# A change to a kernel

A Trainium2 kernel in raw Bass. Each change is traced through the code before it is run; then its result is given, and at the end why.

## The inputs

From the reference program:

~~~python
kernel_name = 'mk_recurrent_d1_jaxref_r4_9406a7'
_drawn_inputs = setup_inputs
def setup_inputs(seed: int=0):
    np.random.seed(seed)
    _w = jnp.asarray
    def _L0_attn_setup():
        import jax, jax.numpy as jnp
        import numpy as np
        import math
        EMBED_DIM = 256
        NUM_HEADS = 16
        HEAD_DIM = EMBED_DIM // NUM_HEADS
        key = jax.random.key(seed)
        ks = jax.random.split(key, 5)
        B, S, D = (2, 512, EMBED_DIM)
        s = 1.0 / math.sqrt(D)
        x = jax.random.normal(ks[0], (B, S, D), dtype=jnp.float32)
        W_qkv = jax.random.normal(ks[1], (3 * D, D), dtype=jnp.float32) * s
        b_qkv = jax.random.normal(ks[2], (3 * D,), dtype=jnp.float32) * 0.01
        W_out = jax.random.normal(ks[3], (D, D), dtype=jnp.float32) * s
        b_out = jax.random.normal(ks[4], (D,), dtype=jnp.float32) * 0.01
        return {'x': x, 'W_qkv': W_qkv, 'b_qkv': b_qkv, 'W_out': W_out, 'b_out': b_out}
    _L0_attn_in = _L0_attn_setup()
    def _L0_ffn_setup():
        import jax, jax.numpy as jnp
        import numpy as np
        B, S, H = (2, 1024, 256)
        I = 128
        E = 8
        TOPK = 2
        NGROUP = 2
        TOPK_GROUP = 1
        ROUTED_SCALE = 1.0
        def _silu(x):
            return x * jax.nn.sigmoid(x)
        key = jax.random.key(seed)
        ks = jax.random.split(key, 9)
        def w(k, shape, s=0.05):
            return jax.random.normal(k, shape, dtype=jnp.float32) * s
        return {'hidden_states': jax.random.normal(ks[0], (B, S, H), dtype=jnp.float32), 'router_weight': w(ks[1], (E, H)), 'correction_bias': w(ks[2], (E,)), 'w_gate': w(ks[3], (E, H, I)), 'w_up': w(ks[4], (E, H, I)), 'w_down': w(ks[5], (E, I, H)), 'sw_gate': w(ks[6], (H, I)), 'sw_up': w(ks[7], (H, I)), 'sw_down': w(ks[8], (I, H))}
    _L0_ffn_in = _L0_ffn_setup()
    _d = {'L0_attn_x': _L0_attn_in['x'], 'L0_attn_W_qkv': _L0_attn_in['W_qkv'], 'L0_attn_b_qkv': _L0_attn_in['b_qkv'], 'L0_attn_W_out': _L0_attn_in['W_out'], 'L0_attn_b_out': _L0_attn_in['b_out'], 'L0_ffn_router_weight': _L0_ffn_in['router_weight'], 'L0_ffn_correction_bias': _L0_ffn_in['correction_bias'], 'L0_ffn_w_gate': _L0_ffn_in['w_gate'], 'L0_ffn_w_up': _L0_ffn_in['w_up'], 'L0_ffn_w_down': _L0_ffn_in['w_down'], 'L0_ffn_sw_gate': _L0_ffn_in['sw_gate'], 'L0_ffn_sw_up': _L0_ffn_in['sw_up'], 'L0_ffn_sw_down': _L0_ffn_in['sw_down']}
    _x0 = _d['L0_attn_x']
    _d['L0_attn_x'] = jax.random.normal(jax.random.fold_in(jax.random.key(seed), 1), (4, 2048, 256), dtype=_x0.dtype)
    del _x0
    return _d
def setup_inputs(seed=0):
    import zlib
    import numpy as np
    out = dict(_drawn_inputs(seed))
    spreads = {}
    factors = {'L0_attn_b_qkv': 35.608,
     'L0_attn_b_out': 44.359,
     'L0_ffn_correction_bias': 14.972,
     'L0_ffn_router_weight': 3.602}
    for name, (base, spread) in spreads.items():
        noise = np.random.default_rng([zlib.crc32(name.encode()), seed]).standard_normal(out[name].shape)
        drawn = base * np.exp(spread * noise) if base else spread * noise
        out[name] = jnp.asarray(drawn.astype(out[name].dtype))
    for name, factor in factors.items():
        out[name] = (out[name] * factor).astype(out[name].dtype)
    return out
~~~

## The kernel

This version passes the check below. Parts that the changes do not touch are left out, as marked.

~~~python
import collections
import itertools
from contextlib import ExitStack
import numpy as np
import concourse.bass as bass
from concourse import mybir
ALU = mybir.AluOpType
ACT = mybir.ActivationFunctionType
AX = mybir.AxisListType
RMAX = bass.bass_isa.ReduceOp.max
F32 = mybir.dt.float32
BF16 = mybir.dt.bfloat16
# ... lines 13 to 15 left out
P = 128
B, S, D = 4, 2048, 256
H, HD = 16, 16
E, I = 8, 128
NE = E + 1
BH = B * H
DC = D // P
TB = 512
NBLK = B * S // TB
BPB = S // TB
TT = TB // P
# ... lines 27 to 62 left out
SCORE = QS * QS * HD ** 0.5
SLOPE_AT, POS_AT = 2.0 ** 15, 2.0 ** 5
SHIFT_AT_Q, SHIFT_AT_K = 2.0 ** 8, 2.0 ** 12
# ... lines 66 to 71 left out
    for _ in range(3):
# ... lines 73 to 78 left out
    for _ in range(3):
# ... lines 80 to 112 left out
    chunks, steps, at = [], [], {}
# ... lines 114 to 149 left out
def constants():
# ... lines 151 to 178 left out
    turn = np.ones((P, 1), np.float32)
# ... lines 180 to 188 left out
    return {
# ... lines 190 to 202 left out
        "spread": as_bf16(np.tile(np.ascontiguousarray(np.transpose(head_of, (2, 1, 0))).reshape(1, H, DC * P), (3, 1, 1))).reshape(3 * H, DC * P),
# ... lines 204 to 214 left out
class Room:
    def __init__(self, nc, ctx, tag, keep):
        self.nc, self.ctx, self.tag, self.held = nc, ctx, tag, keep["held"]
    def sb(self, name, shape, dt=F32):
        return self.ctx.enter_context(self.nc.sbuf_tensor(f"{name}_{self.tag}", shape, dt))
    def ps(self, name, shape, dt=F32):
        return self.ctx.enter_context(self.nc.psum_tensor(f"{name}_{self.tag}", shape, dt))
    def sem(self, name):
        handle = self.nc.alloc_semaphore(name=f"{name}_{self.tag}")
        self.held.append(handle)
        return handle
class Steps:
    def __init__(self, engine, sem, per):
        self.engine, self.sem, self.per = engine, sem, per
    def begin(self, turn):
        self.turn, self.k = turn, 0
    def __call__(self, ins):
        self.k += 1
        ins.then_inc(self.sem, 1)
        self.engine.wait_ge(self.sem, self.turn * self.per + self.k)
    def end(self):
        assert self.k == self.per, (self.k, self.per)
def tokens_stage(nc, a, keep):
    gate_all = keep["gate_all"]
    with ExitStack() as ctx:
        r = Room(nc, ctx, "tok", keep)
        ident = keep["ident"]
# ... lines 242 to 258 left out
        scale = r.sb("scale", [P, 4])
# ... lines 260 to 283 left out
        stat, logits = keep["stat"], keep["logits"]
# ... lines 285 to 288 left out
        AHEAD = 5
# ... lines 290 to 292 left out
        loaded = r.sem("loaded")
# ... lines 294 to 299 left out
        turned = r.sem("turned")
# ... lines 301 to 306 left out
        biased = r.sem("biased")
# ... lines 308 to 311 left out
        scaled = r.sem("scaled")
# ... lines 313 to 356 left out
        block_rows = lambda rows, j: rows[j * TB:(j + 1) * TB, :].rearrange("(t p) d -> p t d", p=P)
        with nc.Block() as block:
            @block.sync
            def _(sp):
# ... lines 361 to 388 left out
                def store_xn(j):
                    sp.wait_ge(xn_ready, j + 1)
                    sp.dma_start(block_rows(keep["xn"], j), x[:, j % 2]).then_inc(xn_stored[j % 2], 16)
# ... lines 392 to 407 left out
                with nc.allow_non_contiguous_dma(reason="512 biases, once"):
                    for group, sem in ((first_loads, raw_in), (loads, loaded)):
# ... lines 410 to 443 left out
            def _(pe):
                def turn(j):
                    pe.wait_ge(xn_ready, j + 1)
                    if j > 0:
                        pe.wait_ge(xT_low, j)
                    for c in range(DC):
                        for t in range(TT):
                            mm = pe.transpose(T[:, c, t * P:(t + 1) * P], x[:, j % 2, t, c * P:(c + 1) * P], ident[:])
                    mm.then_inc(turned, 1)
# ... lines 453 to 513 left out
                for j in range(NBLK):
# ... lines 515 to 521 left out
                    if j == 0:
                        pe.wait_ge(w_high, 3)
                        pe.wait_ge(w_low, 3)
                        pe.wait_ge(loaded, ALL_LOADED)
# ... lines 526 to 531 left out
            def _(pool):
                def top_of(n, lo, hi):
                    nc.gpsimd.partition_all_reduce(power[:, lo:hi], peak[:, lo:hi], P, RMAX).then_inc(topped, 1)
                pool.wait_ge(peaked, 1)
                top_of(0, 0, 3)
                for j in range(NBLK):
                    if j == SCALE_AT:
                        pool.wait_ge(peaked_e, 1)
                        top_of(1, 3, 4)
                    for k, m in enumerate(ORDER):
                        pool.wait_ge(part1, 4 * j + k + 1)
                        nc.gpsimd.tensor_tensor(parts[:, k, 1, :], qk[:, m, :], parts[:, k, 0, :],
                                                ALU.subtract).then_inc(part2, 1)
            @block.scalar
            def _(act):
                def high(n, dst, src):
                    nc.scalar.activation(dst, src, ACT.Copy, scale=scale[:, n:n + 1]).then_inc(w_high, 1)
# ... lines 549 to 556 left out
                def high_experts(k):
                    c, n = PIECES[k]
                    act.wait_ge(scaled, 2)
# ... lines 560 to 574 left out
                def take_logits(j):
                    act.wait_ge(logit_mm, j + 1)
                    nc.scalar.activation(logits[:, j * TT:(j + 1) * TT, :].rearrange("p t e -> p (t e)"), GU[:, 3, 0:TT * E],
                                         ACT.Copy, scale=undo[:, 1:2]).then_inc(logit_out, 1)
                def take_xT(j):
                    act.wait_ge(turned, j + 1)
                    if j > 1:
                        act.wait_ge(gu_mm, j - 1)
                    for c in range(DC):
                        nc.scalar.activation(xT[:, j % 2, 0, c, :], T[:, c, :], ACT.Copy, scale=XS).then_inc(xT_high, 1)
                def gated(j):
# ... lines 586 to 588 left out
                    nc.scalar.activation(hid[:], shared_at(j)[:, 0, :], ACT.Silu, scale=undo[:, 2:3]).then_inc(silu, 1)
# ... lines 590 to 597 left out
                def shift_of(j):
# ... lines 599 to 601 left out
                    nc.scalar.activation(shift[HALF:HALF + H, :], GU[HALF:HALF + H, 2, :], ACT.Identity, bias=lift[HALF:HALF + H, :],
                                         scale=SHIFT_AT_Q / SCORE).then_inc(shift_ready, 1)
# ... lines 604 to 615 left out
                act.wait_ge(scaled, 1)
# ... lines 617 to 651 left out
            def _(dve):
                v = nc.vector
                ln = Steps(dve, ln_step, 3)
                once = Steps(dve, r.sem("dve_once"), 7)
# ... lines 656 to 659 left out
                def scales(lo, hi, n):
# ... lines 661 to 670 left out
                    last.then_inc(scaled, 1)
# ... lines 672 to 697 left out
                def ln_apply(j):
                    dve.wait_ge(std_ready, j + 1)
                    if j > 1:
                        dve.wait_ge(turned, j - 1)
# ... lines 702 to 729 left out
                def gated(j):
# ... lines 731 to 752 left out
                dve.wait_ge(loaded, ALL_LOADED)
                v.tensor_scalar(b_qk[:], b_qk[:], QS, None, ALU.mult).then_inc(biased, 1)
                dve.wait_ge(biased, 1)
# ... lines 756 to 805 left out
def invert(dve, v, keep, b):
    recip, sums, parts, least, most = keep["recip"], keep["sums_in"], keep["recip_parts"], keep["least"], keep["most"]
    at = Steps(dve, keep["inverted"], 6)
# ... lines 809 to 832 left out
def attend_stage(nc, a, keep):
    CHUNKS, STEPS, AT = plan()
    NC, NS = len(CHUNKS), len(STEPS)
# ... lines 836 to 866 left out
    gate_all = keep["gate_all"]
# ... lines 868 to 874 left out
    with ExitStack() as ctx:
        r = Room(nc, ctx, "att", keep)
        Q, V_raw, decay, turn, ident = (keep[n] for n in ("Q", "V_raw", "decay", "turn", "ident"))
# ... lines 878 to 881 left out
        sums, recip, recip_parts = keep["sums_in"], keep["recip"], keep["recip_parts"]
        least, most = keep["least"], keep["most"]
# ... lines 884 to 886 left out
        within = keep["within"]
# ... lines 888 to 916 left out
        score = keep["logits"][:]
# ... lines 918 to 945 left out
        sums_in = r.sem("sums_in")
# ... lines 947 to 963 left out
        per_token = lambda t: t.unsqueeze(1).broadcast_to([P, NT, E])
        per_choice = lambda t: t.unsqueeze(2).broadcast_to([P, NT, E])
        route_loads = [(limit, a["limit"]), (lower[:], a["lower"]), (starts[:], a["starts"]), (lane[:], a["lane"]), (lanes[:], a["lanes"]),
                       (places[:], a["places"]), (tile_of[:], a["tile_of"]),
                       (later[:].bitcast(U16), a["later"]), (every[:].bitcast(U16), a["every"]),
                       (b_c[:], a["correction_bias"].rearrange("(o n) -> o n", o=1).broadcast_to([P, E]))]
# ... lines 970 to 976 left out
        with nc.Block() as block:
            @block.sync
            def _(sp):
                def load_sums(b):
# ... lines 981 to 984 left out
                    sp.dma_start(sums[:], keep["sums"][(b + 1) * H:(b + 2) * H, :].rearrange("h (e c) -> (h e) c", c=D)).then_inc(sums_in, 16)
# ... lines 986 to 1001 left out
                    if b > 0 and h == SIDE_FROM + 1:
                        store_recips(b - 1)
                    if n + 2 < BH:
                        sp.wait_ge(v_in, n + 1)
                        load_v(sp, keep, n + 2)
                        sp.wait_ge(scored, NC * b + FIRST_CHUNK[h + 1])
                        load_head(sp, keep, n + 2)
                sp.wait_ge(recip_out, 48 * (B - 1))
                for n in range(2):
# ... lines 1011 to 1016 stand in the diff
                sp.wait_ge(o_out[0], 128 * (BH // 2))
                sp.wait_ge(o_out[1], 128 * (BH // 2 - 1))
            @block.gpsimd
            def _(pool):
                index = lambda ap: bass.IndirectOffsetOnAxis(ap=ap, axis=0)
                def load_tile(i):
                    if i > 2:
                        pool.wait_ge(ff_down, i - 2)
# ... lines 1025 to 1052 left out
            @block.tensor
            def _(pe):
                def scores(b, c):
# ... lines 1056 to 1063 left out
                    for turn in itertools.zip_longest(*todo):
                        for bank, piece in enumerate(turn):
# ... lines 1066 to 1163 left out
            def _(act):
                def gate_tanh(i):
                    act.wait_ge(ff_gu, 2 * i + 2)
                    if i > 0:
                        act.wait_ge(ff_half, i)
                    nc.scalar.activation(th[:], F[:, 0:TILE_IN], ACT.Tanh, scale=halve[:, 0:1]).then_inc(ff_tanh, 1)
                for b in range(B):
                    for c, chunk in enumerate(CHUNKS):
                        act.wait_ge(scored, NC * b + c + 1)
                        done = FREED[NS * b + chunk.step]
                        home, side = PLACE[NS * b + chunk.step]
                        if c == STEPS[chunk.step].chunks[0] and done > 0:
                            act.wait_ge(pv, done)
                        start = chunk.runs[0][1]
                        nc.scalar.activation(probs[home][:, side + chunk.base:side + chunk.base + chunk.width],
                                             SC[:, (NC * b + c) % SLOTS, start:start + chunk.width], ACT.Exp, scale=1 / SCORE).then_inc(expd, 1)
                        for i in ff_due("tanh", NC * b + c):
                            gate_tanh(i)
            @block.vector
            def _(dve):
# ... lines 1184 to 1186 left out
                def turn_k(n):
                    dve.wait_ge(stacks_in[n % 2], 64 * (n // 2 + 1))
                    v.tensor_scalar(K[n % 2][1][:], K[n % 2][0][:], turn[:], None, ALU.mult).then_inc(k_turned, 1)
# ... lines 1190 to 1208 left out
                def reciprocals(b):
                    dve.wait_ge(sums_in, 16 * (b + 1))
# ... lines 1211 to 1232 left out
                def gated(i):
# ... lines 1234 to 1276 left out
                def route():
# ... lines 1278 to 1362 left out
                    at(v.tensor_tensor(past, starts[:].unsqueeze(2).broadcast_to([P, TILES_IN, E]),
                                       end[:].unsqueeze(1).broadcast_to([P, TILES_IN, E]), ALU.is_ge))
# ... lines 1365 to 1403 left out
                v.memset(least[:], 1.0)
                v.memset(most[:], 1.0).then_inc(extreme, 1)
# ... lines 1406 to 1408 left out
                for n in range(BH):
# ... lines 1410 to 1412 left out
                    for i, c in enumerate(chunks):
# ... lines 1414 to 1428 left out
                            next(guarding, None)
                        for tile in ff_due("take", NC * b + c):
                            take_tile(tile)
                        for tile in ff_due("hid", NC * b + c):
                            gated(tile)
                        for tile in ff_due("y", NC * b + c):
                            take_y(tile)
                        for tile in mix_due(NC * b + c):
                            mix(tile)
# ... lines 1438 to 1447 stand in the diff
        x_more = r.sb("x_more", [P, BPB, TT, D])
# ... lines 1449 to 1476 stand in the diff
            @block.sync
            def _(sp):
                def load_inverse(b):
                    rows = keep["turned"][3 * b * H:3 * (b + 1) * H, :]
# ... lines 1481 to 1489 stand in the diff
                sp.wait_ge(last_out, 128)
                sp.dma_start(sums[:], keep["sums"][B * H:(B + 1) * H, :].rearrange("h (e c) -> (h e) c", c=D)).then_inc(sums_in, 16)
                for j in range(AHEAD, NBLK):
                    sp.wait_ge(done, j - AHEAD + 1)
                    load(j)
# ... lines 1495 to 1500 stand in the diff
                        sp.wait_ge(spread_mm, 2 * BPB)
                        sp.wait_ge(inverse_out, 48)
                        load_inverse(3)
            @block.scalar
            def _(act):
# ... lines 1506 to 1532 stand in the diff
                    b, u = divmod(j, BPB)
                    if u == 0:
                        pe.wait_ge(inverse_in[b % 2], 16 * (b // 2 + 1))
                    if j > 0:
                        pe.wait_ge(scaled, j)
                    for c in range(DC):
                        mm = pe.matmul(PER[:, c, :], spread[:, c, :], inverse[0:3 * H, b % 2, u * TB:(u + 1) * TB], start=True, stop=True)
# ... lines 1540 to 1571 stand in the diff
                        pe.wait_ge(checked, 1)
                        pe.matmul(G[0:1, D:D + 1], fine[:], ones[:], start=True, stop=False)
                        pe.matmul(G[0:1, D:D + 1], within[:], ones[0:H, :], start=False, stop=True).then_inc(counted, 1)
            @block.vector
            def _(dve):
                v = nc.vector
                def scale(j):
                    dve.wait_ge(block_in[j % AHEAD], IN * (j // AHEAD + 1))
# ... lines 1580 to 1612 stand in the diff
                        check()
                dve.wait_ge(counted, 1)
                v.tensor_scalar(keep["redo"][0:1, :], G[0:1, D:D + 1], P + H - 0.5, None, ALU.is_lt)
def general_tokens_stage(nc, a, keep):
    x_all, gate_all = keep["x_all"], keep["gate_all"]
    with ExitStack() as ctx:
        r = Room(nc, ctx, "gen", keep)
        ident = r.sb("ident", [P, P])
        head_of = r.sb("head_of", [P, DC, H])
# ... lines 1622 to 1625 left out
        flat = gate_all[:].rearrange("p t d -> p (t d)")
# ... lines 1627 to 1637 left out
        scale = r.sb("scale", [P, 3])
# ... lines 1639 to 1642 left out
        b_v = r.sb("b_v", [P, D])
        b_c = r.sb("b_c", [P, E])
        b_o = r.sb("b_o", [P, D])
# ... lines 1646 to 1672 left out
        T = r.ps("T", [P, DC, TB])
        GU = r.ps("GU", [P, 4, TB])
        Y = r.ps("Y", [P, 2, TB])
# ... lines 1676 to 1679 left out
        loaded = r.sem("loaded")
# ... lines 1681 to 1684 left out
        turned = r.sem("turned")
# ... lines 1686 to 1692 left out
        scaled = r.sem("scaled")
# ... lines 1694 to 1744 left out
        with nc.Block() as block:
            @block.sync
            def _(sp):
# ... lines 1748 to 1766 left out
                with nc.allow_non_contiguous_dma(reason="512 biases, once"):
                    for group, sem in ((first_loads, raw_in), (gu_loads[:4], raw_gu_in[0]), (gu_loads[4:], raw_gu_in[1]), (loads, loaded)):
                        for dst, src in group:
                            sp.dma_start(dst, src).then_inc(sem, 16)
                with sp.Fori(0, B - 1) as b:
                    for g in range(BPB):
                        sp.wait_ge(turned, b * BPB + g + 1)
                        load_x(b * BPB + g + 1)
                        store_parts(b, g)
                for g in range(BPB):
                    if g < BPB - 1:
                        sp.wait_ge(turned, (B - 1) * BPB + g + 1)
# ... lines 1779 to 1785 left out
            def _(pe):
# ... lines 1787 to 1806 left out
                def turn(j):
                    pe.wait_ge(xn_ready, j + 1)
                    pe.wait_ge(v_out, j + 1)
                    pe.wait_ge(own_read, j + 1)
                    for c in range(DC):
                        for t in range(TT):
                            mm = pe.transpose(T[:, c, t * P:(t + 1) * P], x[:, t, c * P:(c + 1) * P], ident[:])
                    mm.then_inc(turned, 1)
# ... lines 1815 to 1824 left out
                def body(j, par, last):
# ... lines 1826 to 1839 left out
                    pe.wait_ge(loaded, ALL_LOADED)
# ... lines 1841 to 1866 left out
            def _(pool):
# ... lines 1868 to 1892 left out
                pool.wait_ge(loaded, ALL_LOADED)
# ... lines 1894 to 1897 left out
            def _(act):
                def high(n, dst, src):
                    nc.scalar.activation(dst, src, ACT.Copy, scale=scale[:, n:n + 1]).then_inc(w_high, 1)
# ... lines 1901 to 1912 left out
                def take_xT(j, par):
                    act.wait_ge(turned, j + 1)
                    for c in range(DC):
                        nc.scalar.activation(xT[:, par, 0, c, :], T[:, c, :], ACT.Copy, scale=XS).then_inc(xT_high, 1)
                def body(j, par, last):
                    split(j, 0)
                    for e in range(NE):
                        act.wait_ge(gu_mm, NE * j + e + 1)
                        act.wait_ge(down_mm, NE * j + max(e - 1, 0) + 1)
                        nc.scalar.activation(hid[:, e % 2, :], GU[:, 2 * (e % 2), :], ACT.Silu,
                                             scale=undo[:, 2:3]).then_inc(silu, 1)
                        if e == 0:
                            act.wait_ge(logit_mm, j + 1)
                            nc.scalar.activation(score[:].rearrange("p t e -> p (t e)"), Y[:, 0, 0:TT * E], ACT.Sigmoid,
                                                 scale=undo[:, 1:2]).then_inc(sig, 1)
                        if e == 1:
                            act.wait_ge(down_mm, NE * j + 1 + 1)
                            nc.scalar.copy(sum_of(j), Y[:].rearrange("p a n -> p (a n)")).then_inc(added, 1)
# ... lines 1931 to 1951 left out
                act.wait_ge(scaled, 1)
# ... lines 1953 to 1955 left out
                act.wait_ge(scaled, 2)
# ... lines 1957 to 1964 left out
            def _(dve):
# ... lines 1966 to 1968 left out
                once = Steps(dve, r.sem("dve_once"), 12)
# ... lines 1970 to 1973 left out
                def scales(lo, hi, n):
# ... lines 1975 to 1981 left out
                    v.tensor_scalar(undo_q[:], undo[:, 0:1], HD ** -0.5, None, ALU.mult).then_inc(scaled, 1)
# ... lines 1983 to 2125 left out
                dve.wait_ge(loaded, ALL_LOADED)
# ... lines 2127 to 2137 left out
def general_load_stacks(engine, a, keep, n, Q, K, sem, shifted=True):
# ... lines 2139 to 2144 left out
    at = R0
# ... lines 2146 to 2152 left out
def general_attention_stage(nc, a, keep, tag):
    SLOT, BACK = ring_slots()
    with ExitStack() as ctx:
        r = Room(nc, ctx, tag, keep)
        Q = [r.sb(f"Q{n}", [ROWS, S], BF16) for n in range(2)]
# ... lines 2158 to 2167 left out
        least = r.sb("least", [P, TB])
        most = r.sb("most", [P, TB])
# ... lines 2170 to 2173 left out
        loaded = r.sem("loaded")
# ... lines 2175 to 2189 left out
        step, counted = r.sem("step"), r.sem("counted")
        o_out = [r.sem(f"o_out{n}") for n in range(2)]
        with nc.Block() as block:
            @block.sync
            def _(sp):
                def load_v(n, par):
                    sp.dma_start(V_raw[par][:].rearrange("p t d -> p (t d)"), keep["values"][bass.ds(n * P, P), :]).then_inc(v_loaded[par], 16)
                def store(n, par):
                    sp.wait_ge(recip_ready, 4 * (n + 1))
                    lines = keep["recips"][bass.ds(n * BPB, BPB), :]
                    sp.dma_start(lines, recip[HD:P:VW, :]).then_inc(recip_out, 16)
                    sp.wait_ge(recip_out, 16 * (n + 1))
                    sp.dma_start(recip_all[:], lines.unsqueeze(1).broadcast_to([BPB, VW, TB])).then_inc(recip_in, 16)
                    sp.wait_ge(divided, n + 1)
                    sp.dma_start(keep["heads"][bass.ds(n * P, P), :], out[par][:]).then_inc(o_out[par], 16)
                general_load_stacks(sp, a, keep, 0, Q[0], K[0][0], stacks_in[0])
                for dst, src in ((side[:], a["side"]), (fold[:], a["fold"]), (slopes[:], a["slopes"]), (chosen[:], a["chosen"])):
                    sp.dma_start(dst, src).then_inc(loaded, 16)
# ... lines 2208 to 2222 left out
            def _(pool):
                def stage_v(turn, par):
                    pool.wait_ge(v_loaded[par], 16 * (turn + 1))
                    nc.gpsimd.tensor_tensor(V[par][:, :, 0:HD], V_raw[par][:], V[par][:, :, HD:VW], ALU.mult).then_inc(v_in, 1)
                for n in range(2):
                    nc.gpsimd.memset(V[n][:], 1.0)
                nc.gpsimd.drain().then_inc(v_ones, 1)
                pool.wait_ge(v_ones, 1)
                for par in range(2):
                    stage_v(0, par)
                with pool.Fori(1, BH // 2) as i:
                    for par in range(2):
                        pool.wait_ge(pv, KT * (2 * i + par - 1) + DEPTH)
                        stage_v(i, par)
            @block.tensor
            def _(pe):
                def scores(n, turn, par, t):
                    kt, half = t // 2, t % 2
                    if t == 0:
                        pe.wait_ge(stacks_in[par], LOADS * (turn + 1))
# ... lines 2243 to 2280 left out
                pe.wait_ge(loaded, 64)
                pe.wait_ge(step, 4)
                pe.matmul(SC[0:1, 0, 0, 0:1], fine[:], chosen[:], start=True, stop=True).then_inc(counted, 1)
            @block.scalar
            def _(act):
                act.sem_inc(expd, RING)
                act.sem_inc(pv, DEPTH)
                act.sem_inc(out_ready, 2)
                with act.Fori(0, BH // 2) as i:
                    for par in range(2):
                        n = 2 * i + par
                        for t in range(TILES):
                            kt, half = t // 2, t % 2
                            if half == kt // TT // 2:
                                act.wait_ge(folded, KT * n + kt + 1)
                            else:
                                act.wait_ge(scored, TILES * n + t + 1)
                            if half == 0:
                                act.wait_ge(pv, KT * n + kt + 1)
                            nc.scalar.activation(probs[kt % DEPTH][:, half * 2 * TB:(half + 1) * 2 * TB],
                                                 SC[:, SLOT[par * TILES + t]].rearrange("p a b -> p (a b)"), ACT.Exp).then_inc(expd, 1)
            @block.vector
            def _(dve):
                v = nc.vector
                def turn_k(n, turn, par):
                    dve.wait_ge(stacks_in[par], LOADS * (turn + 1))
# ... lines 2307 to 2314 left out
                def read_out(n, turn, par):
                    dve.wait_ge(pv, KT * (n + 1) + DEPTH)
                    dve.wait_ge(o_out[par], 16 * turn + 16)
# ... lines 2318 to 2322 left out
                def extremes(n):
# ... lines 2324 to 2326 left out
                    v.tensor_tensor(most[:], most[:], recip[:], ALU.max).then_inc(extreme, 1)
# ... lines 2328 to 2351 left out
                v.memset(most[:], 1.0).then_inc(extreme, 1)
                dve.wait_ge(loaded, 64)
# ... lines 2354 to 2371 left out
                dve.wait_ge(counted, 1)
                steps(v.tensor_scalar(keep["redo"][0:1, :], SC[0:1, 0, 0, 0:1], BPB - 0.5, None, ALU.is_lt))
                steps.end()
def general_maximum_stage(nc, a, keep):
    with ExitStack() as ctx:
        r = Room(nc, ctx, "max", keep)
        Q = r.sb("Q", [ROWS, S], BF16)
# ... lines 2379 to 2382 left out
        ident = r.sb("ident", [P, P])
# ... lines 2384 to 2388 left out
        loaded, zeroed, stacks_in, k_turned = r.sem("loaded"), r.sem("zeroed"), r.sem("stacks_in"), r.sem("k_turned")
        scored, topped, turned, shift_out, step = (r.sem("scored"), r.sem("topped"), r.sem("turned"),
# ... lines 2391 to 2393 left out
        with nc.Block() as block:
            @block.gpsimd
            def _(pool):
                nc.gpsimd.memset(Q[:], 0.0).then_inc(zeroed, 1)
            @block.scalar
            def _(act):
                for dst, src in ((fold[:], a["fold"]), (slopes[:], a["slopes"]), (side[:], a["side"]), (ident[:], a["ident"])):
                    act.dma_start(dst, src).then_inc(loaded, 16)
            @block.sync
            def _(sp):
                sp.wait_ge(zeroed, 1)
                general_load_stacks(sp, a, keep, 0, Q, K[0], stacks_in, shifted=False)
                def store(n):
                    sp.wait_ge(step, PER * (n + 1))
                    for p in range(RC):
                        sp.dma_start(shifts[bass.ds(n, 1), p, :, :], parts[:, p, :]).then_inc(shift_out, 16)
                with sp.Fori(0, BH - 1) as n:
                    store(n)
                    general_load_stacks(sp, a, keep, n + 1, Q, K[0], stacks_in, shifted=False)
                store(BH - 1)
                sp.wait_ge(shift_out, 16 * RC * BH + 16)
            @block.tensor
            def _(pe):
                pe.wait_ge(loaded, 64)
                with pe.Fori(0, BH) as n:
                    pe.wait_ge(stacks_in, (LOADS - 16) * (n + 1))
                    pe.wait_ge(k_turned, n + 1)
                    for qt in range(KT):
                        pe.wait_ge(topped, KT * n + qt + 1)
                        for bank in range(BPB):
                            stack = K[0 if bank <= qt // TT else 1]
                            mm = pe.matmul(SC[:, bank, :], Q[:, qt * P:(qt + 1) * P], stack[:, bank * TB:(bank + 1) * TB],
                                           start=True, stop=True)
                        mm.then_inc(scored, 1)
                    pe.wait_ge(topped, KT * (n + 1) + 1)
                    pe.transpose(T[0:KT, 0:P], top[:], ident[:]).then_inc(turned, 1)
            @block.vector
            def _(dve):
# ... lines 2432 to 2435 left out
                dve.wait_ge(loaded, 64)
                with dve.Fori(0, BH) as n:
# ... lines 2438 to 2447 left out
                    dve.wait_ge(turned, n + 1)
# ... lines 2449 to 2455 left out
def general_output_stage(nc, a, keep, out_dram):
    x_all, gate_all = keep["x_all"], keep["gate_all"]
    with ExitStack() as ctx:
        r = Room(nc, ctx, "genout", keep)
        w_o = r.sb("w_o", [P, DC, D])
        o = r.sb("o", [P, BPB, DC, TB])
        y = r.sb("y", [P, BPB, TT, D])
        Z = r.ps("Z", [P, 2, 2, TB])
        loaded = r.sem("loaded")
        block_in = [r.sem(f"block_in{n}") for n in range(BPB)]
        projected = r.sem("projected")
        done = r.sem("done")
        stored = [r.sem(f"stored{n}") for n in range(BPB)]
# ... lines 2469 to 2471 left out
        results = out_dram.rearrange("b s d -> (b s) d")
        with nc.Block() as block:
            @block.sync
            def _(sp):
                sp.dma_start(w_o[:], a["wT_out"].rearrange("(c p) n -> p c n", p=P)).then_inc(loaded, 16)
                with sp.Fori(0, B) as b:
                    for g in range(BPB):
                        j, u = b * BPB + g, g
                        sp.wait_ge(done, j + 1)
                        sem = block_in[u]
                        for c in range(DC):
                            sp.dma_start(o[:, u, c, :], heads[bass.ds(b * H + 8 * c, 8), g, 0:HD, :]).then_inc(sem, 16)
            @block.scalar
            def _(act):
                with act.Fori(0, B) as b:
                    for g in range(BPB):
                        j, u = b * BPB + g, g
                        act.wait_ge(done, j + 1 + BPB)
                        act.dma_start(results[bass.ds(j * TB, TB), :].rearrange("(t p) d -> p t d", p=P), y[:, u]).then_inc(stored[u], 16)
                for u in range(BPB):
                    act.wait_ge(stored[u], 16 * (B + 1))
            @block.tensor
            def _(pe):
                pe.wait_ge(loaded, 16)
                with pe.Fori(0, B) as b:
                    for g in range(BPB):
                        j, u = b * BPB + g, g
                        pe.wait_ge(block_in[u], IN * (b + 1))
                        pe.wait_ge(done, j + 3)
                        for t in range(TT):
                            for c in range(DC):
                                mm = pe.matmul(Z[:, u % 2, t // 2, t % 2 * D:(t % 2 + 1) * D], o[:, u, c, t * P:(t + 1) * P],
                                               w_o[:, c, :], start=(c == 0), stop=(c == DC - 1))
                        mm.then_inc(projected, 1)
            @block.vector
            def _(dve):
                v = nc.vector
                steps = Steps(dve, step, BPB)
                def finish(b, g):
                    j, u = b * BPB + g, g
                    dve.wait_ge(projected, j + 1)
                    dve.wait_ge(stored[u], 16 * b + 16)
                    yy = y[:, u]
                    steps(v.tensor_tensor(yy, Z[:, u % 2].rearrange("p a (b d) -> p (a b) d", d=D),
                                          gate_all[:, bass.ds(j * TT, TT), :], ALU.mult))
                    v.tensor_tensor(yy, yy, x_all[:, bass.ds(j * TT, TT), :], ALU.add).then_inc(done, 1)
                dve.sem_inc(done, BPB)
                for u in range(BPB):
                    dve.sem_inc(stored[u], 16)
                with dve.Fori(0, B) as b:
                    steps.begin(b)
                    for g in range(BPB):
                        finish(b, g)
                    steps.end()
def build(nc, a, out):
    with ExitStack() as ctx:
        scratch = lambda name, shape, dt: nc.dram_tensor(name, shape, dt).ap()
        hold = lambda name, shape, dt=F32: ctx.enter_context(nc.sbuf_tensor(name, shape, dt))
        keep = {
            "held": [],
            "gate_all": hold("gate_all", [P, NBLK * TT, D]),
# ... lines 2533 to 2538 left out
            "sums": scratch("sums", ((B + 1) * H, S), F32),
            "turned": scratch("turned", (B * 3 * H, S), BF16),
# ... lines 2541 to 2549 left out
        with ExitStack() as fast:
            pass_on = lambda name, shape, dt=F32: fast.enter_context(nc.sbuf_tensor(name, shape, dt))
            keep |= {
                "stat": pass_on("stat", [P, NBLK, TT]),
                "undo": pass_on("undo", [P, 4]),
                "logits": pass_on("logits", [P, NBLK * TT, E]),
# ... lines 2556 to 2561 left out
                "turn": pass_on("turn", [P, 1]),
                "ident": pass_on("ident", [P, P]),
# ... lines 2564 to 2566 left out
                "w_o": pass_on("w_o", [P, DC, D]),
                "inverse": pass_on("inverse", [P, 2, S], BF16),
                "spread": pass_on("spread", [3 * H, DC, P], BF16),
                "out": [pass_on(f"out{n}", [P, TB]) for n in range(2)],
                "sums_in": pass_on("sums_in", [P, D]),
                "recip": pass_on("recip", [P, D]),
                "recip_parts": pass_on("recip_parts", [P, 3, D], BF16),
                "least": pass_on("least", [P, D]),
                "most": pass_on("most", [P, D]),
                "within": pass_on("within", [H, 1]),
            }
            passed = Room(nc, fast, "pass", keep)
            keep |= {
                "block_in": [passed.sem(f"block_in{n}") for n in range(BPB)],
                "inverse_in": [passed.sem(f"inverse_in{n}") for n in range(2)],
                "w_o_in": passed.sem("w_o_in"),
                "inverted": passed.sem("inverted"),
            }
            keep |= {
                "stacks_in": [passed.sem(f"stacks_in{n}") for n in range(2)],
# ... lines 2587 to 2592 stand in the diff
        redo = nc.values_load(keep["redo"][0:1, 0:1], min_val=0, max_val=1)
        with nc.If(redo != 0), ExitStack() as inner:
            nc.clear_and_free_semaphores(keep["held"])
            nc.all_engine_barrier()
            keep["x_all"] = inner.enter_context(nc.sbuf_tensor("x_all", [P, NBLK * TT, D], F32))
            general_tokens_stage(nc, a, keep)
            general_maximum_stage(nc, a, keep)
            general_attention_stage(nc, a, keep, "top")
            general_output_stage(nc, a, keep, out)
NAMES = {
    "x": "L0_attn_x", "b_qkv": "L0_attn_b_qkv", "b_out": "L0_attn_b_out",
# ... lines 2604 to 2607 left out
def kernel(**inputs):
# ... lines 2609 to 2619 left out
    return result.results[0]["out"]
~~~

## The check

Each version is built for the chip and then run in the instruction-level simulator with its race detector on. The run must end, and the outputs must be finite and agree with the reference within bounds. A version can fail by a data race, a semaphore race, a deadlock, NaN or inf, wrong values, a read of memory that it has not written, or a refusal by the build. The simulator fills memory that was never written with NaN and refuses most reads of bytes that still belong to an earlier tile.

## Change 1, to the kernel above

~~~diff
--- before.py
+++ after.py
@@ -1011,6 +1011,9 @@
                     sp.dma_start(keep["inverse"][0:3 * H, n, :], keep["turned"][3 * H * n:3 * H * (n + 1), :]).then_inc(keep["inverse_in"][n], 16)
                 sp.dma_start(keep["spread"][:].bitcast(U16).rearrange("k c p -> k (c p)"), a["spread"]).then_inc(keep["w_o_in"], 16)
                 sp.dma_start(keep["w_o"][:], a["wT_out"].rearrange("(c p) n -> p c n", p=P)).then_inc(keep["w_o_in"], 16)
+                sp.dma_start(keep["b_o"], a["b_out"].rearrange("(o n) -> o n", o=1).broadcast_to([P, D])).then_inc(keep["w_o_in"], 16)
+                with nc.allow_non_contiguous_dma(reason="256 biases, once"):
+                    sp.dma_start(keep["b_v"], a["b_qkv"].rearrange("(c p) -> p c", p=P)[:, 2 * DC:3 * DC]).then_inc(keep["w_o_in"], 16)
                 sp.wait_ge(mixed, NT)
                 for u in range(BPB):
                     load_block(sp, a, keep, u, keep["o"][:, u], keep["x"][:, u], keep["block_in"][u])
@@ -1438,10 +1441,11 @@
                     if h == H - 1:
                         read_out(n)
 def deliver_stage(nc, a, keep, out_dram):
-    gate_all, w_o, inverse, spread, ident = (keep[n] for n in ("gate_all", "w_o", "inverse", "spread", "ident"))
+    gate_all, w_o, inverse, spread = (keep[n] for n in ("gate_all", "w_o", "inverse", "spread"))
     inverse_in, w_o_in, inverted = keep["inverse_in"], keep["w_o_in"], keep["inverted"]
-    out, sums, least, most, within = (keep[n] for n in ("out", "sums_in", "least", "most", "within"))
-    AHEAD = 2 * BPB
+    sums, least, most, within = (keep[n] for n in ("sums_in", "least", "most", "within"))
+    AHEAD, ROWS_OUT, INVERT_AT, CHECK_AT = 2 * BPB, 4, 4, 8
+    LAST = NBLK - 1
     with ExitStack() as ctx:
         r = Room(nc, ctx, "del", keep)
         o_more = r.sb("o_more", [P, BPB, DC, TB])
@@ -1449,28 +1453,21 @@
         o = [side[:, u] for side in (keep["o"], o_more) for u in range(BPB)]
         x = [side[:, u] for side in (keep["x"], x_more) for u in range(BPB)]
         block_in = [*keep["block_in"], *(r.sem(f"block_in{BPB + u}") for u in range(BPB))]
-        b_o = r.sb("b_o", [P, DC])
-        b_v = r.sb("b_v", [P, DC])
-        b_all = r.sb("b_all", [P, DC])
+        b_rows = r.sb("b_rows", [P, DC, P])
+        b_all = r.sb("b_all", [P, D])
         ones = r.sb("ones", [P, 1])
         fine = r.sb("fine", [P, 1])
-        z = r.sb("z", [P, DC, TB])
-        y = r.sb("y", [P, 2, TT, D])
-        Z = r.ps("Z", [P, DC, TB])
-        Y = r.ps("Y", [P, 2, TB])
+        y = r.sb("y", [P, ROWS_OUT, TT, D])
+        Y = r.ps("Y", [P, 2, 2, TB])
         PER = r.ps("PER", [P, DC, TB])
         G = r.ps("G", [P, TB])
-        loaded = r.sem("loaded")
-        carried, summed = r.sem("carried"), r.sem("summed")
+        b_ready, carried = r.sem("b_ready"), r.sem("carried")
         last_out, sums_in, inverse_out = r.sem("last_out"), r.sem("sums_in"), r.sem("inverse_out")
-        spread_mm, scaled = r.sem("spread_mm"), r.sem("scaled")
-        projected, taken, turned = r.sem("projected"), r.sem("taken"), r.sem("turned")
-        gated = r.sem("gated")
-        weighed, done = r.sem("weighed"), r.sem("done")
-        checked, counted = r.sem("checked"), r.sem("counted")
-        stored = [r.sem(f"stored{n}") for n in range(2)]
+        spread_mm, scaled, projected = r.sem("spread_mm"), r.sem("scaled"), r.sem("projected")
+        gated, summed, weighed, done, last_done = r.sem("gated"), r.sem("summed"), r.sem("weighed"), r.sem("done"), r.sem("last_done")
+        checked, counted, check_step = r.sem("checked"), r.sem("counted"), r.sem("check_step")
+        stored = [r.sem(f"stored{n}") for n in range(ROWS_OUT)]
         IN = 16 * (DC + 1)
-        CHECK_AT = 8
         results = out_dram.rearrange("b s d -> (b s) d")
         block_rows = lambda rows, j: rows[j * TB:(j + 1) * TB, :].rearrange("(t p) d -> p t d", p=P)
         with nc.Block() as block:
@@ -1481,9 +1478,6 @@
                     sp.dma_start(inverse[0:3 * H, b % 2, :], rows).then_inc(inverse_in[b % 2], 16)
                 def load(j):
                     load_block(sp, a, keep, j, o[j % AHEAD], x[j % AHEAD], block_in[j % AHEAD])
-                with nc.allow_non_contiguous_dma(reason="512 biases, once"):
-                    sp.dma_start(b_v[:], a["b_qkv"].rearrange("(c p) -> p c", p=P)[:, 2 * DC:3 * DC]).then_inc(loaded, 16)
-                    sp.dma_start(b_o[:], a["b_out"].rearrange("(c p) -> p c", p=P)).then_inc(loaded, 16)
                 store_head(sp, keep, BH - 1, [last_out, last_out])
                 for j in range(BPB, AHEAD):
                     load(j)
@@ -1495,6 +1489,7 @@
                     if j == AHEAD + 2:
                         sp.wait_ge(spread_mm, BPB)
                         load_inverse(2)
+                    if j == AHEAD + 4:
                         sp.wait_ge(inverted, 6 * B)
                         store_inverse(sp, keep, B - 1, inverse_out)
                     if j == AHEAD + 5:
@@ -1506,27 +1501,26 @@
                 def gate(j):
                     tiles = gate_all[:, j * TT:(j + 1) * TT, :].rearrange("p t d -> p (t d)")
                     nc.scalar.activation(tiles, tiles, ACT.Silu).then_inc(gated, 1)
-                def take(j, n):
-                    act.wait_ge(projected, DC * j + n + 1)
-                    if j > 0:
-                        act.wait_ge(turned, DC * (j - 1) + n + 1)
-                    nc.scalar.activation(z[:, n], Z[:, n], ACT.Identity, bias=b_all[:, n:n + 1], scale=1.0).then_inc(taken, 1)
                 def store(j):
-                    act.wait_ge(done, j + 1)
-                    act.dma_start(block_rows(results, j), y[:, j % 2]).then_inc(stored[j % 2], 16)
+                    if j == LAST:
+                        act.wait_ge(last_done, 1)
+                    else:
+                        act.wait_ge(done, j + 1)
+                    act.dma_start(block_rows(results, j), y[:, j % ROWS_OUT]).then_inc(stored[j % ROWS_OUT], 16)
                 gate(0)
                 gate(1)
-                act.wait_ge(summed, 1)
                 for j in range(NBLK):
-                    for n in range(DC):
-                        take(j, n)
                     if j + 2 < NBLK:
                         gate(j + 2)
-                    if j > 0:
-                        store(j - 1)
-                store(NBLK - 1)
-                for u in range(2):
-                    act.wait_ge(stored[u], 16 * (NBLK // 2))
+                    store(j)
+                for u in range(ROWS_OUT):
+                    act.wait_ge(stored[u], 16 * (NBLK // ROWS_OUT))
+            @block.gpsimd
+            def _(pool):
+                for j in range(LAST):
+                    pool.wait_ge(weighed, j + 1)
+                    yy = y[:, j % ROWS_OUT]
+                    nc.gpsimd.tensor_tensor(yy, yy, x[j % AHEAD], ALU.add).then_inc(done, 1)
             @block.tensor
             def _(pe):
                 def spread_inverse(j):
@@ -1540,32 +1534,22 @@
                     mm.then_inc(spread_mm, 1)
                 def project(j):
                     pe.wait_ge(scaled, j + 1)
-                    for n in range(DC):
-                        if j > 0:
-                            pe.wait_ge(taken, DC * (j - 1) + n + 1)
+                    if j > 1:
+                        pe.wait_ge(summed, j - 1)
+                    for t in range(TT):
                         for c in range(DC):
-                            mm = pe.matmul(Z[:, n, :], w_o[:, c, n * P:(n + 1) * P], o[j % AHEAD][:, c, :], start=(c == 0), stop=(c == DC - 1))
-                        mm.then_inc(projected, 1)
-                def turn(j):
-                    if j > 0:
-                        pe.wait_ge(weighed, j)
-                    for n in range(DC):
-                        pe.wait_ge(taken, DC * j + n + 1)
-                        for t in range(TT):
-                            at = t % 2 * D + n * P
-                            mm = pe.transpose(Y[:, t // 2, at:at + P], z[:, n, t * P:(t + 1) * P], ident[:])
-                        mm.then_inc(turned, 1)
-                pe.wait_ge(w_o_in, 32)
+                            mm = pe.matmul(Y[:, j % 2, t // 2, t % 2 * D:(t % 2 + 1) * D], o[j % AHEAD][:, c, t * P:(t + 1) * P],
+                                           w_o[:, c, :], start=(c == 0), stop=(c == DC - 1))
+                    mm.then_inc(projected, 1)
+                pe.wait_ge(w_o_in, 64)
                 spread_inverse(0)
-                pe.wait_ge(loaded, 32)
-                for n in range(DC):
-                    for c in range(DC):
-                        mm = pe.matmul(G[:, n:n + 1], w_o[:, c, n * P:(n + 1) * P], b_v[:, c:c + 1], start=(c == 0), stop=(c == DC - 1))
+                pe.wait_ge(b_ready, 1)
+                for c in range(DC):
+                    mm = pe.matmul(G[:, 0:D], b_rows[:, c, :], w_o[:, c, :], start=(c == 0), stop=(c == DC - 1))
                 mm.then_inc(carried, 1)
                 spread_inverse(1)
                 for j in range(NBLK):
                     project(j)
-                    turn(j)
                     if j + 2 < NBLK:
                         spread_inverse(j + 2)
                     if j == CHECK_AT:
@@ -1580,33 +1564,37 @@
                     dve.wait_ge(spread_mm, j + 1)
                     v.tensor_tensor(o[j % AHEAD], o[j % AHEAD], PER[:], ALU.mult).then_inc(scaled, 1)
                 def finish(j):
-                    dve.wait_ge(turned, DC * (j + 1))
+                    dve.wait_ge(projected, j + 1)
+                    if j >= ROWS_OUT:
+                        dve.wait_ge(stored[j % ROWS_OUT], 16 * (j // ROWS_OUT))
+                    yy = y[:, j % ROWS_OUT]
+                    v.tensor_tensor(yy, Y[:, j % 2].rearrange("p a (b d) -> p (a b) d", d=D),
+                                    b_all[:].unsqueeze(1).broadcast_to([P, TT, D]), ALU.add).then_inc(summed, 1)
+                    dve.wait_ge(summed, j + 1)
                     dve.wait_ge(gated, j + 1)
-                    if j > 1:
-                        dve.wait_ge(stored[j % 2], 16 * (j // 2))
-                    yy = y[:, j % 2]
-                    v.tensor_tensor(yy, Y[:].rearrange("p a (b d) -> p (a b) d", d=D),
-                                    gate_all[:, j * TT:(j + 1) * TT, :], ALU.mult).then_inc(weighed, 1)
-                    dve.wait_ge(weighed, j + 1)
-                    v.tensor_tensor(yy, yy, x[j % AHEAD], ALU.add).then_inc(done, 1)
+                    v.tensor_tensor(yy, yy, gate_all[:, j * TT:(j + 1) * TT, :], ALU.mult).then_inc(weighed, 1)
+                    if j == LAST:
+                        dve.wait_ge(weighed, j + 1)
+                        v.tensor_tensor(yy, yy, x[j % AHEAD], ALU.add).then_inc(last_done, 1)
                 def check():
-                    at = Steps(dve, checked_step, 3)
+                    at = Steps(dve, check_step, 3)
                     at.begin(0)
                     at(v.tensor_scalar(most[:], most[:], MOST_RECIP, None, ALU.is_le))
                     at(v.tensor_scalar(least[:], least[:], LEAST_RECIP, None, ALU.is_ge))
                     at(v.tensor_tensor(least[:], least[:], most[:], ALU.mult))
                     v.tensor_reduce(fine[:], least[:], AX.X, ALU.min).then_inc(checked, 1)
                     at.end()
-                checked_step = r.sem("checked_step")
+                dve.wait_ge(w_o_in, 64)
+                v.tensor_copy(b_rows[:], keep["b_v"].unsqueeze(2).broadcast_to([P, DC, P])).then_inc(b_ready, 1)
                 v.memset(ones[:], 1.0)
                 scale(0)
                 dve.wait_ge(carried, 1)
-                v.tensor_tensor(b_all[:], b_o[:], G[:, 0:DC], ALU.add).then_inc(summed, 1)
+                v.tensor_tensor(b_all[:], keep["b_o"], G[:, 0:D], ALU.add)
                 for j in range(NBLK):
                     if j + 1 < NBLK:
                         scale(j + 1)
                     finish(j)
-                    if j == 2:
+                    if j == INVERT_AT:
                         dve.wait_ge(sums_in, 16)
                         for _ in invert(dve, v, keep, B - 1):
                             pass
@@ -2587,6 +2575,8 @@
                 "v_loaded": [passed.sem(f"v_loaded{n}") for n in range(2)],
                 "consts_in": passed.sem("consts_in"),
             }
+            flat_logits = keep["logits"][:].rearrange("p t e -> p (t e)")
+            keep |= {"b_o": flat_logits[:, 0:D], "b_v": flat_logits[:, D:D + DC]}
             tokens_stage(nc, a, keep)
             attend_stage(nc, a, keep)
             deliver_stage(nc, a, keep, out)
~~~

### Trace

1. The hunks in order.
 - attend sync tail: two DMAs added into `keep["b_o"]` [128, 256] and `keep["b_v"]` [128, 2], both on `w_o_in`.
 - deliver header: `ident` and `out` dropped; `ROWS_OUT = 4`, `INVERT_AT = 4`, `LAST = 15`.
 - allocations: `z` and `Z` gone, `y` four deep, `b_rows`, `b_all` [128, 256], `Y` [128, 2, 2, 512]; semaphores `b_ready`, `last_done`, `check_step` added, `loaded`, `taken`, `turned` removed.
 - sync: bias loads removed; last inverse store moved from j = 10 to j = 12.
 - scalar: `take` removed, `store(j)` in place of `store(j - 1)`.
 - gpsimd: new residual add for blocks 0 to 14.
 - tensor: projection straight to token rows; bias matmul over `b_rows`.
 - vector: bias add, gate multiply, residual add only for block 15; `b_all` written without an increment.
 - build: `b_o` and `b_v` are views of `logits`.

2. Views. `logits` is [128, 64, 8], 512 columns per partition. `b_o` takes 0 to 255 and `b_v` 256 to 257, which are inside and disjoint. `score = keep["logits"][:]` names the same bytes in attend. The new DMAs follow `sp.wait_ge(recip_out, 48 * (B - 1))`, so they follow the stores of the third batch's reciprocals. The body and placement of `route()` are left out, so where the last score read falls cannot be traced. No printed line puts such a read after that wait.

3. `w_o_in`: four DMAs give 64, and both `pe.wait_ge(w_o_in, 64)` and `dve.wait_ge(w_o_in, 64)` ask for the full total. No smaller threshold remains among the printed waits. The Trainium skill (DMA: Bandwidth & Descriptors) says only the full increment shows that data landed; 64 requires all four.

4. Bias arithmetic. `b_rows[k, c, m]` is V bias 128c + k for every m. `pe.matmul(G[:, 0:D], b_rows[:, c, :], w_o[:, c, :], ...)` has K = 128, M = 128, N = 256, so every output row is the V bias projected through `w_o`. The copy's `b_ready` precedes PE's read. `G[:, 0:D]` is 1 KiB, inside one bank. `b_all` adds the b_out row, the right layout for token rows.

5. Projection. The stationary operand is `o[...][:, c, t * P:(t + 1) * P]` (channels by tokens) and the moving one is `w_o[:, c, :]`, giving tokens by 256. For t = 0 and 1 the halves share a bank. Each group of two matmuls closes before the next starts, so a later start clears bits but no data still being accumulated. PSUM: `Y` 4 banks, `PER` 2, `G` 1, seven in all.

6. Does `Y` get overwritten early? project(0) uses side 0 and project(1) side 1. project(2) waits `summed >= 1`, incremented by the read of side 0. At j = 9 the wait is 8, met by finish(7), the last reader of side 1. At j = 15 it is 14, met by finish(13). Closed by `pe.wait_ge(summed, j - 1)`.

7. `y` slots. Blocks 0 to 3 use fresh slots. finish(4) waits `stored[0] >= 16`, the store of block 0; finish(9) waits `stored[1] >= 32`; finish(15) waits `stored[3] >= 48`. The scalar queue reaches 64 on each of four semaphores, matching `16 * (NBLK // ROWS_OUT)`.

8. Pool add. It waits `weighed >= j + 1`; DVE passed the `block_in` wait for that block's scale before. Both inputs are SBUF and the output is SBUF, legal for GpSimd. `done` comes only from Pool, 15 increments. Store 15 takes `last_done` instead, whose add follows `dve.wait_ge(weighed, 16)`. `load(8)` waits `done >= 1`; that add follows projection 0 through `summed` and `weighed`, so both `o[0]` and `x[0]` are free. `load(15)` waits 8.

9. Cycles. Scalar gates 0 and 1, then gate 2 before store 0, so finish(j) always has its gate. At j = 12 sync waits `done >= 5`, then `inverted >= 24`, produced after finish(4). At j = 13 it waits `done >= 6`, `spread_mm >= 8` and `inverse_out >= 48`, and loads inverse 3. PE needs that for spread 12 only after project(10), so loads 13 to 15 are not blocked by it. check() still follows invert, and PE's wait on `checked` follows project(8). No cycle appears.

10. `G` again. The count writes column 256 of the bank that DVE read for `b_all`. PE first waits `checked`, incremented by a later DVE instruction than that read. This also covers `ones`. No collision is visible.

11. Who orders `b_all`? The writer is `v.tensor_tensor(b_all[:], keep["b_o"], G[:, 0:D], ALU.add)`, with no `then_inc`. The removed version put `summed` there, and the scalar reader waited on it. The new reader is on DVE itself: `b_all[:].unsqueeze(1).broadcast_to([P, TT, D])` in finish(0). Could one of the waits in between cover the write?
 - scale(1) waits its `block_in` and `spread_mm >= 2`. PE's second spread needs `scaled >= 1`, incremented by scale(0), before the `b_all` write.
 - finish(0) waits `projected >= 1`. project(0) needs `scaled >= 1`, again scale(0). `carried` is also before the write.
 - `summed`, `gated` and `weighed` waits come after the first read is issued.
 So every wait DVE passes can be met with the `b_all` write still in flight.

12. Does queue order on DVE close it? One instruction, scale(1), stands between writer and reader. The Trainium skill (VectorE: DVE Perf Modes) says the DRAIN does not make a same-engine read-after-write safe, and that the back end treats such a pair as needing a semaphore. It also reports that one intervening DVE op removed the stale reads measured on hardware. That makes wrong values unlikely, but it is not a semaphore edge for a race detector. scale(1) increments `scaled` to 2, yet DVE does not wait for 2 before finish(0). The code itself waits for DVE results it reads back, as in `dve.wait_ge(summed, j + 1)` before the multiply of `yy`. The pair is left unordered by anything printed.

13. Space: `y` grows by 8 KiB, `z` frees 4 KiB, `b_rows` and `b_all` add 2 KiB, so about 6 KiB net; the total cannot be formed from the printed lines.

14. Ranking. The unsynchronised write and read of `b_all` exists on every schedule and is met at block 0. The alias of `logits` stays unproved either way. Arithmetic, slots, counts and banks close. The forecast is a data race on `b_all` between the bias sum and the first finish; what could still let it through is the intervening scale(1), if the checker counts it as ordering.

Verdict before the run: it fails with a data race (chance of passing: 25 in 100).

### Result

The version failed with a data race.

~~~text
RaceCondition: Single-core race (core 0)
READ(b_all_del) without proper synchronization with prior op WRITE(b_all_del) which is DVE instruction #2641, but this READ is only synchronized with DVE instructions through #2640.
Prior Instruction I-30087 : DVE TensorTensor wait:S[carried_del]>=1 out=[dt.float32@b_all_del_set:[[256, 128], [1, 256]]] in=[dt.float32@logits_set:[[512, 128], [1, 256]], dt.float32@G_del_set:[[512, 128], [1, 256]]] op=AluOpType.add 
Current Instruction I-30092 : DVE TensorTensor wait:S[projected_del]>=1 out=[dt.float32@y_del_set:[[4096, 128], [1, 1024]]] in=[dt.float32@Y_del_set:[[2048, 128], [1, 1024]], dt.float32@b_all_del_set:[[256, 128], [0, 4], [1, 256]]] op=AluOpType.add  update:S[summed_del]++1
~~~

## Trying a fix

Steps 11 and 12 found it. DVE #2641 (I-30087, waiting `carried_del` >= 1) is the unincremented `b_all` sum; I-30092, waiting `projected_del` >= 1, is the read in `finish(0)`, covered only through #2640. The sum needs an increment that DVE awaits before reading.

~~~diff
--- before.py
+++ after.py
@@ -1590,5 +1590,6 @@
                 scale(0)
                 dve.wait_ge(carried, 1)
-                v.tensor_tensor(b_all[:], keep["b_o"], G[:, 0:D], ALU.add)
+                v.tensor_tensor(b_all[:], keep["b_o"], G[:, 0:D], ALU.add).then_inc(b_ready, 1)
+                dve.wait_ge(b_ready, 2)
                 for j in range(NBLK):
                     if j + 1 < NBLK:
~~~

The copy into `b_rows` brings `b_ready` to 1 and the sum to 2, so DVE passes the new wait only once `b_all` is written, and every `finish` follows it. PE's wait for 1 stays exact: the second increment follows `carried`, hence that wait. No semaphore or space is added, and no cycle. What remains is a fault hidden behind the race, in later blocks or the values; the printed counts close. Chance of passing: 90 in 100.

The patched version passed the check.

The run confirms that the `b_all` pair was the one fault the check met; the patched version was not run on a chip. The patch cures it: the read now depends on the write's completion. The whole change is kept. It also makes `scale(1)` wait for the sum, an order that a wait placed just before the first `finish` would not add.

## Why change 1 failed

The deciding rule comes from the message: queue order on DVE is not synchronisation, even with another instruction in between. In the earlier kernel the sum raised `summed`, and the scalar engine waited for it with `act.wait_ge(summed, 1)`. The change moved the reader to DVE and gave `summed` to another instruction. Harm on a chip is unclear and not run: `scale(1)` stands between, and the page that step 12 cites reports that one intervening DVE op removed the stale reads it measured.

The trace in hindsight. Step 11 decided it, by tracing the waits before the first read back to `scale(0)`, ahead of the `b_all` write. Step 12 correctly kept the measured effect of an intervening op apart from a semaphore edge. Steps 2 and 13 stayed open because the routing lines and the full allocation are left out. The patched version keeps the `logits` views and the same allocations, so in the simulator and the build neither doubt is a fault.

To carry over. When a change moves the consumer of a once-computed tile onto the engine that produces it, check that an explicit drain of that engine stands between the two, or that the producer, or a later compute instruction on that engine, still increments a semaphore and that some wait before the first read depends on that increment, even with another instruction in between.
